# A change to a kernel

A Trainium2 kernel in raw Bass. Each change is traced through the code before it is run; then its result is given, and at the end why.

## The inputs

From the reference program:

~~~python
kernel_name = 'mk_conv_seq_d2_conv_nchw256_r2_c8f706'
~~~

The reference program's inputs, by name, type and shape:

~~~text
x: float32 [4, 128, 32, 32]
L0_conv_tm1_w: float32 [4, 128, 3, 3]
L0_conv_tm1_b: float32 [4]
L0_conv_tr1_w: float32 [2, 128, 3, 3]
L0_conv_tr1_b: float32 [2]
L0_conv_dcn1_w: float32 [128, 128, 3, 3]
L0_conv_bn1_g: float32 [128]
L0_conv_bn1_b: float32 [128]
L0_conv_tm2_w: float32 [4, 128, 3, 3]
L0_conv_tm2_b: float32 [4]
L0_conv_tr2_w: float32 [2, 128, 3, 3]
L0_conv_tr2_b: float32 [2]
L0_conv_dcn2_w: float32 [128, 128, 3, 3]
L0_conv_bn2_g: float32 [128]
L0_conv_bn2_b: float32 [128]
L1_conv_wq: float32 [16, 128]
L1_conv_bq: float32 [16]
L1_conv_wk: float32 [16, 128]
L1_conv_bk: float32 [16]
L1_conv_wv: float32 [128, 128]
L1_conv_bv: float32 [128]
L1_conv_gamma: float32 []
~~~

## The kernel

This version passes the check below. Parts that the changes do not touch are left out, as marked.

~~~python
import concourse.bass as bass
from concourse import mybir
from contextlib import ExitStack
def deform_resblock_attention(nc, x, tm_w, tm_b, tr_w, tr_b, dcn_w, bn_g, bn_b,
                              wq, bq, wk, bk, wv, bv, gamma, out, tables):
    f32, i32, bf16 = mybir.dt.float32, mybir.dt.int32, mybir.dt.bfloat16
    ALU, ACT, AX = mybir.AluOpType, mybir.ActivationFunctionType, mybir.AxisListType
    N, C, H, W = x.shape
    HW = H * W
    PIX = N * HW
    P = 128
    assert N * W == P and C == P
# ... lines 13 to 15 left out
    BANK = 512
    TS = HW // P
    TROWS = P // W
    GTILES = BANK // P
    IGROUPS = TS // GTILES
    GROUPS = N * IGROUPS
    GT = TAPS * GTILES
    ITILES = IGROUPS * GT
    TILES = GROUPS * GT
    DENSE_FROM = TAPS // 2
    DENSE = [2] * GROUPS
    MOST = max(DENSE)
    GATHER = [[k for k in range(TAPS) if not DENSE_FROM <= k < DENSE_FROM + d] for d in DENSE]
    STEPS = [len(taps) for taps in GATHER]
    FIRST = [sum(STEPS[:g]) for g in range(GROUPS + 1)]
    BLOCKS = [(g, s) for g in range(GROUPS) for s in range(STEPS[g])]
    NB = len(BLOCKS)
# ... lines 33 to 39 stand in the diff
    ST_RING = 6
    SEL_RING = 3
    PARTS = 3
    HK = PARTS * W
    ROUND = 12582912.0
    REACH = P - W
    BN_EPS = 1e-5
    D = wq.shape[0]
    LAYERS = 2
    BV = LAYERS * NOFF
    GAM = BV + C
    ROWLEN = GAM + 1
    Q_PARTS = "hhmmhl"
    K_PARTS = "hmhmlh"
    STACK = len(Q_PARTS) * D
    KROWS = STACK + 3
    PART_AT = {part: i * 2 * D for i, part in enumerate("hml")}
    COPIES = len(PART_AT)
    assert COPIES * 2 * D == STACK
    with ExitStack() as ctx:
        def sb(name, shape, dt=f32):
            return ctx.enter_context(nc.sbuf_tensor(name, shape, dt))
        def sem(name):
            return ctx.enter_context(nc.semaphore(name))
        X = sb("X", [P, PIX])
        A = [sb(f"A{l}", [P, PIX]) for l in range(LAYERS)]
# ... lines 66 to 93 left out
        HS = sb("HS", [HK, 2, MOST, 2, BANK], bf16)
        SEL = sb("SEL", [P, QT + 1, P], bf16)
        ST = sb("ST", [P, ST_RING, BANK])
        CTD = sb("CTD", [P, BANK])
        V = sb("V", [P, V_RING, GTILES, C])
        U = sb("U", [P, V_RING, GTILES, C])
        CT = sb("CT", [P, 2, BANK])
# ... lines 101 to 105 left out
        stats = sb("stats", [P, GROUPS, 6])
# ... lines 107 to 118 left out
        qk_T = sb("qk_T", [P, STACK])
        pick = sb("pick", [STACK, 2, STACK], bf16)
        wv_T = sb("wv_T", [P, C])
        cols_row = sb("cols_row", [1, 3, STACK])
        cols = sb("cols", [STACK, 3])
        nmax = sb("nmax", [P, N, TS])
        nmax_r = sb("nmax_r", [P, 2, TS])
        nmax_p = sb("nmax_p", [P, 2, 3, TS], bf16)
        einv = sb("einv", [P, N, TS])
        stacks = sb("stacks", [P, N, 2, HW], bf16)
        yT = ST[:, 0:2, :].rearrange("p r (t c) -> p (r t) c", c=C)
        dcn_nat = [A[1][:, l * C * TAPS:(l + 1) * C * TAPS] for l in range(LAYERS)]
        stack_words = stacks[:].rearrange("p n b k -> p (n b k)").bitcast(f32)
        off_nat = [A[1][0:NOFF, LAYERS * C * TAPS:(LAYERS + 1) * C * TAPS], stack_words[0:NOFF, 0:C * TAPS]]
        stack_tail = stack_words[:, C * TAPS:]
        HX = stack_tail[:, 0:2 * BANK].rearrange("p (r k) -> p r k", r=2)
        HATS = MOST * GTILES * 2 * W
        hatf, hatr = [stack_tail[:, 2 * BANK + j * HATS:2 * BANK + (j + 1) * HATS]
                      .rearrange("p (t a w) -> p t a w", a=2, w=W) for j in range(2)]
        F = A[1]
        probs = A[0][:].rearrange("p (r k) -> p r k", r=4)
        PRING = 4
        qk32 = XT[0:STACK, 0:TS, :].rearrange("p t k -> p (t k)")
        resid = XT[0:STACK, TS:2 * TS, :].rearrange("p t k -> p (t k)")
        pieces = XT[0:STACK, 2 * TS:2 * TS + TS // 2, :].rearrange("p t k -> p (t k)").bitcast(bf16)
        gflat = G[:].rearrange("p a b c -> p (a b c)")
        vT = gflat[:, 0:N * TS * (C + 1)].rearrange("p (n t c) -> p n t c", n=N, t=TS)
        parts = gflat[0:STACK, 5 * HW:5 * HW + HW // 2].bitcast(bf16)
        OUT = gflat[:, 6 * HW:7 * HW].rearrange("p (b k) -> p b k", b=2)
        seli = gflat[:, 0:(QT + 1) * P].bitcast(i32).rearrange("p (q j) -> p q j", j=P)
        bank = [ctx.enter_context(nc.psum_tensor(f"bank{i}", [P, BANK], f32))[:] for i in range(2)]
        pair = [ctx.enter_context(nc.psum_tensor(f"pair{i}", [P, 2 * BANK], f32)) for i in range(3)]
        bank += [pair[2][:, 0:BANK], pair[2][:, BANK:2 * BANK]]
        out_acc = bank[0:3]
# ... lines 153 to 156 left out
        conv_acc = pair[0][:, 0:BANK]
        dense_acc = pair[0][:, BANK:2 * BANK]
        hat_acc = pair[1][:, 0:BANK]
        job_acc = pair[1][:, BANK:2 * BANK]
# ... lines 161 to 203 left out
        misc_free = sem("misc_free")
        first_v = sem("first_v")
# ... lines 206 to 210 left out
        stack_first = sem("stack_first")
        pick_ready = sem("pick_ready")
        keymax_full = sem("keymax_full")
        keymax_free = sem("keymax_free")
        score_full = sem("score_full")
        max_split = sem("max_split")
        stack_full = sem("stack_full")
        expd = sem("expd")
        weighed = sem("weighed")
# ... lines 220 to 246 left out
        AHEAD = 2
        TURN_AT = {n: 2 + 2 * (n - AHEAD) for n in range(AHEAD, N)}
        SUMS_AT = {n: TURN_AT[N - 1] + 2 + 3 * (n - AHEAD) for n in range(AHEAD, N)}
        TURN_FIRST = {at: n for n, at in TURN_AT.items()}
        TURN_SECOND = {at + 1: n for n, at in TURN_AT.items()}
        PRODUCTS = {at: n for n, at in SUMS_AT.items()}
        SUM_X = {at + 1: n for n, at in SUMS_AT.items()}
        SUM_Y = {at + 2: n for n, at in SUMS_AT.items()}
        RELU = {at - 2: n for n, at in TURN_AT.items()}
        POSITIONS = max(SUM_Y) + 1
        WEIGHTS = {6: 1, POSITIONS + 1: 2, POSITIONS + 3: 3}
# ... lines 258 to 264 stand in the diff
            for at, count in enumerate(ROWS[g]):
                done = sum(ROWS[g][:at])
                USED[FIRST[g] - (g > 0) + at] = [(g, y) for y in range(done, done + count)]
        TAP_DONE = {i: (g, y // QT) for i, rows in USED.items() for g, y in rows if y % QT == QT - 1}
        def hat_op(i):
            g, s = BLOCKS[i]
            if g + 1 == GROUPS:
                return None
            return ({2: ("turn", 0), 3: ("spread", 0), 4: ("turn", 1), 6: ("spread", 1)} if g == 0 else
                    {0: ("turn", 0), 2: ("spread", 0), 4: ("turn", 1), 6: ("spread", 1)}).get(s)
        def hats_step(i):
            if i < 2:
                return 1, {0: "split", 1: "last"}[i]
            g, s = BLOCKS[i]
            if g + 2 >= GROUPS:
                return None, None
            return g + 2, {2: "first", 4: "split", 6: "last"}.get(s)
        def casts_step(i):
            if i < 2:
                return 1, {0: "top", 1: "middle"}[i]
            g, s = BLOCKS[i]
            if g + 2 >= GROUPS:
# ... lines 287 to 293 stand in the diff
            return (hat_acc if n < AHEAD else job_acc)[:, 0:TS * TAPS * NOFF]
        def setup_acc(i):
            return pair[0][:, BANK:2 * BANK] if i < 4 else job_acc
        def block_tile(i):
            g, s = BLOCKS[i]
# ... lines 299 to 316 stand in the diff
        def slot_max(n, step):
            return SLOT_MAX[n].get(step, ())
        def misc_jobs(n, step):
            return [job for job in MISC[n].get(step, ()) if job[1] < N]
        LAST_JOBS = [("y", N - 1, half) for half in range(2)]
# ... lines 322 to 360 stand in the diff
            def load_image(n):
                sp.dma_start(X[:, n * HW:(n + 1) * HW], x[n].rearrange("c h w -> c (h w)")).then_inc(x_in[n], 16)
            def load_dcn(m):
                sp.dma_start(dcn_nat[m][:], dcn_w[m].rearrange("o c i j -> o (c i j)")).then_inc(dcnw_in[m], 16)
            def write_table(l, n):
                sp.wait_ge(xt_dve, l * N + n + 1)
                sp.wait_ge(xt_act, l * N + n + 1)
                for s, (dy, dx) in enumerate(CORNERS):
                    first = TABLE_AT[n] + W + 1 - (dy * W + dx)
                    sp.dma_start(tables[min(n, 1)][first:first + HW, s * C:(s + 1) * C].rearrange("(t p) c -> p t c", p=P),
                                 XT[:, n * TS:(n + 1) * TS, :]).then_inc(table_out[l][n], 16)
# ... lines 372 to 404 left out
            for n in range(N):
                for half in range(2):
                    sp.wait_ge(out_ready, n * 2 + half + 1)
                    sp.dma_start(out[n].rearrange("c h w -> c (h w)")[:, half * BANK:(half + 1) * BANK],
# ... lines 409 to 412 left out
        def _(pool):
# ... lines 414 to 432 left out
            for j, held in enumerate((Q_PARTS, K_PARTS)):
                for b, part in enumerate(held):
                    at = PART_AT[part] + j * D
                    last = pool.tensor_copy(pick[:, j, b * D:(b + 1) * D], identb[0:STACK, at:at + D])
            last.then_inc(pick_ready, 1)
            for l in range(LAYERS):
                pool.wait_ge(fill_out, 16 * FILLS)
                for i, (g, s) in enumerate(BLOCKS):
# ... lines 441 to 446 left out
                    for r in range(GTILES):
# ... lines 448 to 450 left out
                        at = block_tile(i) + r
                        pool.indirect_dma_start(
                            G[:, i % UNITS, r, :], None, tables[min(n, 1)][:, :],
                            bass.IndirectOffsetOnAxis(rowi[:, at:at + 1], 0)) \
                            .then_inc(gathered[i % UNITS][r], 16)
            pool.wait_ge(turned_cp[1], NB)
            pool.memset(stacks[STACK:KROWS, :, 0, :], 1.0).then_inc(ones_ready, 1)
            pool.wait_ge(ones_ready, 1)
            pool.memset(vT[:, :, :, C:C + 1], 1.0).then_inc(ones_ready, 1)
            pool.wait_ge(ones_ready, 2)
        @block.scalar
        def _(act):
# ... lines 463 to 468 left out
            for l in range(LAYERS):
                def relu_input(n):
                    if l:
                        own = slice(n * HW, (n + 1) * HW)
                        act.activation(XN[1][:, own], A[0][:, own], ACT.Relu, bias=bn_shift,
                                       scale=bn_scale).then_inc(xn_ready, 1)
                def z_copy(n):
                    act.wait_ge(z_pe, l * N + n + 1)
                    act.copy(ZS[:].rearrange("p x t j -> p t x j"),
                             z_acc(n).rearrange("p (t x j) -> p t x j", t=TS, x=KH)).then_inc(z_act, 1)
                def u_copy(n):
                    act.wait_ge(u_pe, l * N + n + 1)
                    act.copy(US[:].rearrange("p t y j -> p (t y j)"), u_acc).then_inc(u_act, 1)
                def xt_copy(n):
# ... lines 483 to 485 left out
                    act.copy(XT[:, n * TS + 4:(n + 1) * TS, :], turn_acc(n, 1)[:]).then_inc(xt_act, 1)
                def setup(i):
                    act.wait_ge(setup_pe, i + 1)
                    if i == 0:
                        act.copy(off_T[0][:], setup_acc(i)[:, 0:TAPS * NOFF])
                        act.copy(rowb[:, 0:NOFF], setup_acc(i)[:, 128:128 + NOFF])
                    elif i < 7:
                        m, third = divmod(i - 1, 3)
                        k0, k1 = (0, 4, 8, 9)[third:third + 2]
                        act.copy(dcn_T[m][:, k0:k1, :].rearrange("p k o -> p (k o)"), setup_acc(i)[:, 0:(k1 - k0) * P])
                    else:
                        act.copy(off_T[1][:], setup_acc(i)[:, 0:TAPS * NOFF])
                        act.copy(rowb[:, NOFF:ROWLEN], setup_acc(i)[:, 128:128 + ROWLEN - NOFF])
                        act.copy(wv_T[:], setup_acc(i)[:, 384:512])
                        act.copy(cols[:], setup_acc(i)[0:STACK, 60:63])
                        for j in range(2):
                            at = 320 + j * 32
                            act.copy(qk_T[:].rearrange("p (c j d) -> p c j d", j=2, d=D)[:, :, j, :],
                                     setup_acc(i)[:, at:at + D].unsqueeze(1).broadcast_to([P, COPIES, D]))
                    act.drain().then_inc(setup_cp, 1)
                if l:
                    act.wait_ge(norm_ready, 1)
                    act.wait_ge(acc_cp[0], GROUPS)
# ... lines 509 to 535 left out
                def hats_top(g):
# ... lines 537 to 540 left out
                    act.copy(HP[:, g % 2, 0:tiles, :, 0, :].rearrange("p t a w -> p (t a) w"),
                             hatf[:, 0:tiles].rearrange("p t a w -> p (t a) w")).then_inc(hats_high[l], 1)
                def hats_middle(g):
                    act.wait_ge(hats_rest[l], g + 1)
                    tiles = DENSE[g] * GTILES
                    act.copy(HP[:, g % 2, 0:tiles, :, 1, :].rearrange("p t a w -> p (t a) w"),
                             hatr[:, 0:tiles].rearrange("p t a w -> p (t a) w")).then_inc(hats_mid[l], 1)
                def hats_copy(g, j):
                    act.wait_ge(hats_turned[l], TAP0[g] + j + 1)
                    act.copy(HS[:, g % 2, j, :, :].rearrange("q a p -> q (a p)"),
                             hat_acc.bitcast(bf16)[0:HK, :]).then_inc(hs_ready[l], 1)
                def column_copy(g, j):
# ... lines 553 to 556 left out
                    act.copy(HX[:, d % 2, :], hat_acc).then_inc(hx_ready[l], 1)
                def dense_copy(g, j):
# ... lines 559 to 562 left out
                    act.copy(CTD[:], dense_acc).then_inc(dense_cp[l], 1)
                def group_copy(g):
                    act.wait_ge(conv_mm[l], FIRST[g + 1])
                    act.copy(A[l][:, g * BANK:(g + 1) * BANK], conv_acc).then_inc(acc_cp[l], 1)
# ... lines 567 to 576 left out
                for i, (g, s) in enumerate(BLOCKS):
# ... lines 578 to 580 left out
                    act.copy(CT[:, i % 2, :], turn_bank).then_inc(turned_cp[l], 1)
                    if i + 3 < NB:
                        if BLOCKS[i + 3][1] == 0 and BLOCKS[i + 3][0] % IGROUPS == 0:
                            act.wait_ge(wgt_ready, l * N + BLOCKS[i + 3][0] // IGROUPS + 1)
                        scale(i + 3, range(0, GTILES // 2))
                    if i and hat_op(i - 1):
                        what, j = hat_op(i - 1)
                        (hats_copy if what == "turn" else column_copy)(BLOCKS[i - 1][0] + 1, j)
# ... lines 589 to 594 left out
                    made, what = casts_step(i)
                    if what == "top":
                        hats_top(made)
                    if what == "middle":
# ... lines 599 to 609 left out
                group_copy(GROUPS - 1)
                act.wait_ge(var_ready, l + 1)
                act.sqrt(root, veps).then_inc(root_ready, 1)
            act.activation(warm[:], ones[:, 0:1], ACT.Exp)
            act.wait_ge(norm_ready, 2)
            def relu(n):
                for half in range(2):
                    own = slice(n * HW + half * BANK, n * HW + (half + 1) * BANK)
                    act.wait_ge(res_add, 2 * n + half + 1)
                    act.activation(F[:, own], F[:, own], ACT.Relu, bias=bn_shift).then_inc(f_ready, 1)
            def cols_of(half):
                return slice(half * BANK, (half + 1) * BANK) if half is not None else slice(0, HW)
            def misc_copy(job):
                what, n, half = job
                if what == "p":
# ... lines 625 to 627 left out
                    act.activation(qk32[:, cols_of(half)], job_bank(job)[0:STACK], ACT.Identity,
                                   bias=cols[:, 0:1]).then_inc(qk_cp, 1)
                    if n:
                        act.wait_ge(qk_cp, 2 * n + half + 1)
                        act.sem_inc(misc_free, 1)
                if what in "qk" and (n or what == "q"):
                    act.wait_ge(misc_full, JOB[job] + 1)
                    act.copy(stacks[0:STACK, n, "qk".index(what), cols_of(half)],
                             job_bank(job)[0:STACK]).then_inc(stack_ready, 1)
                    if n:
                        act.wait_ge(stack_ready, 2 + 4 * (n - 1) + 2 * "qk".index(what) + half + 1)
                        act.sem_inc(misc_free, 1)
            def high(n, half=None):
                act.wait_ge(qk_cp, 2 * n + (half if half is not None else 1) + 1)
                if n:
                    act.wait_ge(pieces_ready, piece_no(n - 1, 1) + 1)
                act.copy(parts[:, cols_of(half)], qk32[:, cols_of(half)]).then_inc(part_cast, 1)
# ... lines 645 to 654 stand in the diff
                    act.wait_ge(misc_full, JOB["y", n - 1, 1] + 1)
                for t in range(YD, TS):
# ... lines 657 to 672 stand in the diff
                high(0, half)
            for half in range(2):
                middle(0, half)
            for half in range(2):
                misc_copy(("q", 0, half))
            relu(1)
# ... lines 679 to 699 stand in the diff
                    for job in misc_jobs(n, step):
                        misc_copy(job)
                    if n + 1 < N and step == SPLIT + 1:
                        rows_copy(n + 1)
                    high_at, middle_at = (4, 5) if n == 0 else (1, 3)
                    if n + 2 < N and step == high_at:
                        high(n + 2)
                    if n + 2 < N and step == middle_at:
                        middle(n + 2)
                    if n + 1 < N and step == TS - 1:
                        exps(n + 1, 0)
# ... lines 711 to 714 left out
        def _(dve):
            steps = [0]
            def step(instruction):
                steps[0] += 1
                instruction.then_inc(dve_step, 1)
                dve.wait_ge(dve_step, steps[0])
# ... lines 721 to 734 left out
            def tile_range(n0, n1):
                return slice(n0 * ITILES, n1 * ITILES)
            def positions(n0, n1):
                tiles = tile_range(n0, n1)
                off = OFT[:, n0:n1, :, :].rearrange("p n t j -> p j (n t)")
                cur = slice(n0 * TS, n1 * TS)
# ... lines 741 to 743 left out
                dve.tensor_tensor(rowpos[:, :, 0, cur], base[:, :, cur], off[:, 0:4:2], ALU.subtract)
                dve.tensor_copy(rowpos[:, :, 1, cur], base[:, :, cur])
                step(dve.tensor_tensor(rowpos[:, :, 2, cur], base[:, :, cur], off[:, 0:4:2], ALU.add))
                for a in range(2):
# ... lines 748 to 751 left out
                    dve.tensor_tensor(dst[:, 0], src, cross, ALU.subtract)
# ... lines 753 to 755 left out
            def sample_rows(n0, n1):
# ... lines 757 to 762 left out
                for n in range(n0, n1):
                    own = tile_range(n, n + 1)
                    last = dve.tensor_scalar(rowi[:, own], rowf[:, own], float(TABLE_AT[n] + W + 1), None, ALU.add)
                last.then_inc(rows_ready, 1)
            def bilinear_weights(n):
                tiles = tile_range(n, n + 1)
                step(dve.tensor_tensor(dist[:, 0], pos[:, :, tiles], low[:, :, tiles], ALU.subtract))
# ... lines 770 to 779 left out
            for l in range(LAYERS):
# ... lines 781 to 803 left out
                positions(1, AHEAD)
                sample_rows(1, AHEAD)
                dve.wait_ge(wgt_ready, l * N + 1)
                def corner_sums(i):
                    for r in range(GTILES):
                        tile = block_tile(i) + r
                        dve.wait_ge(gathered[i % UNITS][r], gathers(l, i))
                        dve.wait_ge(scaled[l], GTILES * i + r + 1)
                        for corner_no, to in ((1, V), (2, U)):
                            last = dve.scalar_tensor_tensor(
                                to[:, i % V_RING, r, :], G[:, i % UNITS, r, corner_no * C:(corner_no + 1) * C],
# ... lines 815 to 821 stand in the diff
                def hats_first(g):
                    tiles = DENSE[g] * GTILES
                    at = g * GT + DENSE_FROM * GTILES
                    hat2 = hatf[:, 0:tiles].rearrange("p t a w -> p (t a) w")
                    step(dve.tensor_tensor(
                        hatf[:, 0:tiles],
                        pos[:, :, at:at + tiles].rearrange("p a t -> p t a").unsqueeze(3)
                        .broadcast_to([P, tiles, 2, W]),
                        grid_w[:].unsqueeze(1).unsqueeze(1).broadcast_to([P, tiles, 2, W]), ALU.subtract))
                    step(dve.scalar_tensor_tensor(hat2, hat2, -1.0, hat2, ALU.mult, ALU.max))
                    dve.tensor_scalar(hat2, hat2, 1.0, -1.0, ALU.min, ALU.add).then_inc(hats_full[l], 1)
                def hats_split(g):
# ... lines 834 to 836 left out
                    dve.tensor_tensor(hatr[:, 0:tiles].rearrange("p t a w -> p (t a) w"),
                                      hatf[:, 0:tiles].rearrange("p t a w -> p (t a) w"),
                                      HP[:, g % 2, 0:tiles, :, 0, :].rearrange("p t a w -> p (t a) w"),
                                      ALU.subtract).then_inc(hats_rest[l], 1)
                def hats_last(g):
# ... lines 842 to 844 left out
                    dve.tensor_tensor(HP[:, g % 2, 0:tiles, :, 2, :].rearrange("p t a w -> p (t a) w"),
                                      hatr[:, 0:tiles].rearrange("p t a w -> p (t a) w"),
                                      HP[:, g % 2, 0:tiles, :, 1, :].rearrange("p t a w -> p (t a) w"),
                                      ALU.subtract).then_inc(hats_ready[l], 1)
# ... lines 849 to 857 left out
                def group_stats(g):
                    dve.wait_ge(acc_cp[l], g + 1)
                    dve.bn_stats(stats[:, g, :], A[l][:, g * BANK:(g + 1) * BANK]).then_inc(acc_stats[l], 1)
# ... lines 861 to 869 left out
                for i, (g, s) in enumerate(BLOCKS):
# ... lines 871 to 873 left out
                    if more:
                        if BLOCKS[i + 2][1] == 0 and BLOCKS[i + 2][0] % IGROUPS == 0:
                            dve.wait_ge(wgt_ready, l * N + BLOCKS[i + 2][0] // IGROUPS + 1)
# ... lines 877 to 881 left out
                    made, what = hats_step(i)
                    if what == "first":
                        hats_first(made)
                    if what == "split":
                        hats_split(made)
                    if what == "last":
# ... lines 888 to 898 left out
                group_stats(GROUPS - 1)
                dve.wait_ge(acc_stats[l], GROUPS)
# ... lines 901 to 912 left out
                dve.tensor_tensor(bn_shift, bn[l][:, 1:2], mscale, ALU.subtract).then_inc(norm_ready, 1)
            dve.wait_ge(norm_ready, LAYERS)
            dve.wait_ge(acc_cp[1], GROUPS)
            def add_residual(n):
                for half in range(2):
                    own = slice(n * HW + half * BANK, n * HW + (half + 1) * BANK)
                    dve.scalar_tensor_tensor(F[:, own], F[:, own], bn_scale, X[:, own], ALU.mult,
                                             ALU.add).then_inc(res_add, 1)
            def cols_of(half):
                return slice(half * BANK, (half + 1) * BANK) if half is not None else slice(0, HW)
            def take_high(n, half=None):
                at = cols_of(half)
                dve.wait_ge(part_cast, cast_no(n, half or 0) + 1)
                dve.scalar_tensor_tensor(resid[:, at], parts[:, at], cols[:, 1:2], qk32[:, at],
                                         ALU.mult, ALU.add).then_inc(resid_ready, 1)
            def take_middle(n, half=None):
                at = cols_of(half)
                dve.wait_ge(part_cast, cast_no(n, 2 + half if half is not None else 1) + 1)
                if n:
                    dve.wait_ge(misc_full, JOB["k", n - 1, 1] + 1)
                dve.scalar_tensor_tensor(pieces[:, at], parts[:, at], cols[:, 2:3], resid[:, at],
                                         ALU.mult, ALU.add).then_inc(pieces_ready, 1)
            def first_stack(half):
                dve.wait_ge(misc_full, JOB["k", 0, half] + 1)
                dve.tensor_copy(stacks[0:STACK, 0, 1, cols_of(half)],
                                job_bank(("k", 0, half))[0:STACK]).then_inc(stack_first, 1)
            def key_max(n, t):
# ... lines 940 to 956 stand in the diff
                    tiles = min(3, TS - t)
                    sums = out_acc[t // 3][:, 0:tiles * (C + 1)].rearrange("p (t c) -> p t c", c=C + 1)[:, :, C]
                    dve.reciprocal(einv[:, n, t:t + tiles], sums).then_inc(einv_ready, 1)
                dve.wait_ge(einv_ready, 3 * (n + 1))
                for t in range(YD):
                    dve.tensor_scalar(yT[:, t, :], out_tile(t)[:, 0:C], einv[:, n, t:t + 1], None,
                                      ALU.mult).then_inc(y_ready, 1)
            def misc_copy(job):
                what, n, half = job
                if what == "v":
                    dve.wait_ge(misc_full, JOB[job] + 1)
                    dve.tensor_tensor(vT[:, n, 4 * half:4 * half + 4, 0:C],
                                      job_bank(job).rearrange("p (t c) -> p t c", c=C),
                                      rowb[:, BV:BV + C].unsqueeze(1).broadcast_to([P, 4, C]),
                                      ALU.add).then_inc(misc_free if n else first_v, 1)
                if what == "y":
# ... lines 973 to 975 left out
                    dve.scalar_tensor_tensor(OUT[:, half, :], job_bank(job), rowb[:, GAM:GAM + 1],
                                             F[:, n * HW + half * BANK:n * HW + (half + 1) * BANK],
                                             ALU.mult, ALU.add).then_inc(out_ready, 1)
                    dve.wait_ge(out_ready, 2 * n + half + 1)
                    dve.sem_inc(misc_free, 1)
            add_residual(0)
            add_residual(1)
            for half in range(2):
                take_high(0, half)
            for half in range(2):
# ... lines 986 to 1010 stand in the diff
                        split_max(n + 1)
                    for job in misc_jobs(n, at):
                        misc_copy(job)
                    high_at, middle_at = (4, 5) if n == 0 else (2, 4)
                    if n + 2 < N and at == high_at:
                        take_high(n + 2)
                    if n + 2 < N and at == middle_at:
                        take_middle(n + 2)
                    if n + 3 < N and at == 4:
                        add_residual(n + 3)
            normalise(N - 1)
            for job in LAST_JOBS:
                misc_copy(job)
        @block.tensor
        def _(pe):
# ... lines 1026 to 1035 left out
            for l in range(LAYERS):
                def turn_input(n, half):
                    if n >= AHEAD:
                        if half:
                            pe.wait_ge(xt_dve, l * N + n + 1)
                        elif n > AHEAD:
                            pe.wait_ge(xt_act, l * N + n)
                    elif l * N + n:
# ... lines 1044 to 1052 left out
                def products(n, half):
                    if half == 0:
# ... lines 1055 to 1059 left out
                        elif n > AHEAD:
                            pe.wait_ge(off_ready, l * N + n)
                        elif l and n == 0:
# ... lines 1063 to 1085 left out
                def setup(i):
# ... lines 1087 to 1101 left out
                    elif i < SETUPS - 1:
                        m, third = divmod(i - 1, 3)
# ... lines 1104 to 1106 left out
                    else:
                        pe.wait_ge(small_in, 16 * SMALL)
                        pe.wait_ge(consts_dve, 2 + MASKS)
                        for j in range(3):
                            pe.matmul(setup_acc(i)[0:STACK, 60 + j:61 + j], cols_row[:, j, :], ones[:, 0:1],
# ... lines 1112 to 1133 left out
                    turn_input(0, 1)
                    products(0, 0)
                    products(0, 1)
                    sum_x(0)
                    sum_y(0)
                for n in range(1, AHEAD):
                    image_in(n)
                    turn_input(n, 0)
                    turn_input(n, 1)
                    products(n, 0)
                    products(n, 1)
# ... lines 1145 to 1151 stand in the diff
                        pe.wait_ge(corner[l], GTILES * (i + 1))
                    if i:
                        pe.wait_ge(turned_cp[l], i)
                    for r in range(GTILES):
                        to = turn_bank[:, r * P:(r + 1) * P]
                        last = pe.matmul(to, V[:, i % V_RING, r, :], ident, start=True, stop=by_dve, is_transpose=True)
                        if not by_dve:
                            last = pe.matmul(to, U[:, i % V_RING, r, :], ident, start=False, stop=True,
                                             is_transpose=True)
                    last.then_inc(turned[l], 1)
                def turn_hats(g, j):
# ... lines 1163 to 1179 left out
                def spread_rows(g, y):
                    j, t = divmod(y, QT)
# ... lines 1182 to 1187 left out
                def use_dense(g, y):
                    j, t = divmod(y, QT)
# ... lines 1190 to 1203 left out
                def conv(i):
                    g, s = BLOCKS[i]
# ... lines 1206 to 1208 left out
                    pe.matmul(conv_acc, dcn_T[l][:, GATHER[g][s], :], CT[:, i % 2, :], start=(s == 0),
                              stop=(s == STEPS[g] - 1)).then_inc(conv_mm[l], 1)
# ... lines 1211 to 1226 left out
                for i, (g, s) in enumerate(BLOCKS):
# ... lines 1228 to 1249 left out
                    if hat_op(i):
                        what, j = hat_op(i)
                        (turn_hats if what == "turn" else spread_columns)(g + 1, j)
# ... lines 1253 to 1257 left out
            pe.wait_ge(acc_cp[1], GROUPS)
            pe.wait_ge(identb_ready, 1)
            def misc_job(job):
                what, n, half = job
                to = job_bank(job)
                if misc_uses(job) > 0:
                    pe.wait_ge(misc_free, misc_uses(job))
                if what == "p":
                    if n == 1:
                        if half == 0:
                            pe.wait_ge(stack_ready, 2)
                        else:
                            pe.wait_ge(stack_first, 2)
                    pe.wait_ge(f_ready, 2 * n + half + 1)
                    last = pe.matmul(to[0:STACK], qk_T[:], F[:, n * HW + half * BANK:n * HW + (half + 1) * BANK],
                                     start=True, stop=True)
                elif what in "qk":
                    pe.wait_ge(pieces_ready, piece_no(n, half) + 1)
                    last = pe.matmul(to[0:STACK], pick[:, "qk".index(what), :],
                                     pieces[:, half * BANK:(half + 1) * BANK], start=True, stop=True)
                elif what == "v":
                    for j in range(4):
                        at = n * HW + (4 * half + j) * P
                        last = pe.matmul(to[:, j * P:(j + 1) * P], F[:, at:at + P], wv_T[:], start=True, stop=True)
                else:
                    pe.wait_ge(y_ready, n * YD + min(4 * half + 4, YD))
                    if half:
                        pe.wait_ge(y_act, (n + 1) * (TS - YD))
                    last = transposes(to, [yT[:, 4 * half + j, :] for j in range(4)])
                last.then_inc(misc_full, 1)
            def key_scores(n, t):
                if t == 0:
# ... lines 1290 to 1353 stand in the diff
            warm_up(3, misc[:])
            pe.wait_ge(pick_ready, 1)
            for job in FIRST_JOBS[4:]:
                misc_job(job)
            key_scores(0, 0)
            key_scores(0, 1)
# ... lines 1360 to 1397 stand in the diff
                        key_scores(n + 1, t)
                    for job in jobs:
                        misc_job(job)
            for job in LAST_JOBS:
                misc_job(job)
_LAYER = ['tm{}_w', 'tm{}_b', 'tr{}_w', 'tr{}_b', 'dcn{}_w', 'bn{}_g', 'bn{}_b']
_ATTN = ['wq', 'bq', 'wk', 'bk', 'wv', 'bv', 'gamma']
def kernel(**inputs):
    import numpy as _np
    import concourse.bacc as _bacc
    from concourse import mybir as _mybir
# ... lines 1409 to 1427 left out
~~~

## The check

Each version is built for the chip and then run in the instruction-level simulator with its race detector on. The run must end, and the outputs must be finite and agree with the reference within bounds. A version can fail by a data race, a semaphore race, a deadlock, NaN or inf, wrong values, a read of memory that it has not written, or a refusal by the build. The simulator fills memory that was never written with NaN and refuses most reads of bytes that still belong to an earlier tile.

## Change 1, to the kernel above

~~~diff
--- before.py
+++ after.py
@@ -33,7 +33,7 @@
     TAP0 = [sum(DENSE[:g]) for g in range(GROUPS + 1)]
     NT = TAP0[GROUPS]
     QT = TS
-    ADD_STEPS = (1, 3, 5)
+    ADD_STEPS = [(1, 3, 5)] * (GROUPS - 1) + [tuple(range(STEPS[GROUPS - 1]))]
     CORNERS = [(0, 0), (0, 1), (1, 0), (1, 1)]
     UNITS = 4
     V_RING = 4
@@ -258,7 +258,7 @@
         LATE_SETUP = {POSITIONS + 1 + i: 4 + i for i in range(4)}
         SETUPS = 8
         assert POSITIONS < FIRST[3] and max(WEIGHTS) + 3 < FIRST[4]
-        ROWS = [[2, 3, 3, 3, 3, 2] if g == 0 else [2, 2, 2, 2, 3, 3, 2] for g in range(GROUPS)]
+        ROWS = [[2, 3, 3, 3, 3, 2]] + [[2, 2, 2, 2, 3, 3, 2]] * (GROUPS - 2) + [[3, 3, 2, 3, 3, 2]]
         USED = {}
         for g in range(GROUPS):
             assert sum(ROWS[g]) == QT * DENSE[g]
@@ -287,7 +287,7 @@
                 return None, None
             return g + 2, {3: "top", 5: "middle"}.get(s)
         def added(i):
-            return sum(s in ADD_STEPS for g, s in BLOCKS[:i])
+            return sum(s in ADD_STEPS[g] for g, s in BLOCKS[:i])
         def turn_acc(n, half):
             return xt_acc[half] if n < AHEAD else job_acc
         def z_acc(n):
@@ -299,18 +299,17 @@
             return g * GT + GATHER[g][s] * GTILES
         def gathers(l, i):
             return 16 * (l * len(range(i % UNITS, NB, UNITS)) + i // UNITS + 1)
-        HALVES = 2 * TS
         FIRST_JOBS = [("p", 0, 0), ("p", 0, 1), ("v", 0, 0), ("v", 0, 1),
                       ("q", 0, 0), ("k", 0, 0), ("q", 0, 1), ("k", 0, 1)]
         START_JOBS = [("p", 1, 0), ("p", 1, 1)]
-        MISC = {0: {0: (("q", 1, 0), ("q", 1, 1)), 1: (("k", 1, 0), ("k", 1, 1)), 2: (("p", 2, 0),),
+        MISC = {0: {0: (("q", 1, 0), ("q", 1, 1), ("k", 1, 0)), 1: (("k", 1, 1),), 2: (("p", 2, 0),),
                     3: (("p", 2, 1),), 4: (("v", 1, 0),), 5: (("v", 1, 1),),
                     6: (("q", 2, 0), ("q", 2, 1)), 7: (("k", 2, 0), ("k", 2, 1))}}
         for n in range(1, N):
             MISC[n] = {0: (("p", n + 2, 0), ("p", n + 2, 1)), 1: (("v", n + 1, 0),), 2: (("v", n + 1, 1),),
                        3: (("y", n - 1, 0),), 4: (("y", n - 1, 1),), 5: (("q", n + 2, 0), ("q", n + 2, 1)),
                        6: (("k", n + 2, 0), ("k", n + 2, 1))}
-        SLOT_MAX = [{2: (0, 1), 3: (2, 3), 4: (4, 5), 5: (6, 7)},
+        SLOT_MAX = [{1: (0,), 2: (1, 2), 3: (3,), 4: (4, 5), 5: (6, 7)},
                     {0: (0,), 1: (1, 2), 2: (3,), 3: (4, 5), 4: (6,), 5: (7,)},
                     {0: (0, 1), 1: (2, 3), 2: (4,), 3: (5,), 4: (6,), 5: (7,)}, {}]
         SPLIT = 5
@@ -322,39 +321,35 @@
         JOBS = FIRST_JOBS + START_JOBS + [j for n in range(N) for step in range(TS) for j in misc_jobs(n, step)] \
             + LAST_JOBS
         JOB = {job: i for i, job in enumerate(JOBS)}
-        TWO_BANKS = 6
         OWN_BANK = {("q", 0, 0): pair[0][:, 0:BANK], ("k", 0, 0): pair[0][:, BANK:2 * BANK],
                     ("q", 0, 1): out_acc[2][:]}
         for half in range(2):
             OWN_BANK["p", 0, half] = pair[1][:, half * BANK:(half + 1) * BANK]
             OWN_BANK["v", 0, half] = out_acc[half][:]
-        for what in "pqk":
-            OWN_BANK[what, 1, 0] = out_acc[2][:]
+        OWN_BANK["p", 1, 0] = out_acc[2][:]
+        for half in range(2):
+            OWN_BANK["q", 1, half] = pair[0][:, half * BANK:(half + 1) * BANK]
         OWN_BANK["y", N - 1, 1] = pair[1][:, 0:BANK]
         def job_bank(job):
             return OWN_BANK[job] if job in OWN_BANK else misc[:]
         def misc_uses(job):
             uses = JOB[job] - len(FIRST_JOBS)
-            return uses - 1 if uses < TWO_BANKS or job == LAST_JOBS[1] else uses
-        def pass_no(n, j):
-            return j if n == 0 else HALVES + (n - 1) * TS + j
+            if job[:2] == ("q", 1):
+                return 0
+            if job == ("k", 1, 0):
+                return len(START_JOBS)
+            return uses - 1 if job in START_JOBS or job == LAST_JOBS[1] else uses
         def cast_no(n, i):
             return i if n == 0 else 4 + 2 * (n - 1) + i
         def piece_no(n, i=0):
             return i if n == 0 else n + 1
         def max_no(n, t):
-            return (t if t < 4 else t + 1) if n == 0 else TS + 2 + (n - 1) * (TS + 1) + t
-        def rows_no(n, half):
-            return 5 * half + 4 if n == 0 else max_no(n, TS)
-        def prob_slot(n, j):
-            if n == 0:
-                return probs[:, j % HALVES // 2 % PRING, j % 2 * BANK:(j % 2 + 1) * BANK]
-            return probs[:, ((n - 1) * TS + j) % PRING, :]
+            return n * (TS + 1) + t
         YD = 2 * 3
         def out_tile(t):
             return out_acc[t // 3][:, (t % 3) * (C + 1):(t % 3 + 1) * (C + 1)]
         def keymax_pair(n, t):
-            return pair[t % 2 if n == 0 and t < 4 else 0]
+            return pair[t % 2 if n == 0 else 0]
         block = ctx.enter_context(nc.Block())
         @block.sync
         def _(sp):
@@ -645,10 +640,9 @@
             def middle(n, half=None):
                 act.wait_ge(resid_ready, piece_no(n, half) + 1)
                 act.copy(parts[:, cols_of(half)], resid[:, cols_of(half)]).then_inc(part_cast, 1)
-            def rows_copy(n, half=None):
-                act.wait_ge(keymax_full, rows_no(n, half) + 1)
-                act.copy(stacks[STACK:KROWS, n, 1, cols_of(half)], pair[0][STACK:KROWS, cols_of(half)]) \
-                    .then_inc(stack_full, 1)
+            def rows_copy(n):
+                act.wait_ge(keymax_full, max_no(n, TS) + 1)
+                act.copy(stacks[STACK:KROWS, n, 1, :], pair[0][STACK:KROWS, :]).then_inc(stack_full, 1)
             def normalise(n):
                 act.wait_ge(einv_ready, 3 * (n + 1))
                 if n:
@@ -657,16 +651,11 @@
                     act.activation(yT[:, t, :], out_tile(t)[:, 0:C], ACT.Copy,
                                    scale=einv[:, n, t:t + 1]).then_inc(y_act, 1)
             def exps(n, j):
-                i = pass_no(n, j)
+                i = n * TS + j
                 act.wait_ge(score_full, i + 1)
-                if n == 0:
-                    if j >= TS:
-                        act.wait_ge(weighed, j - TS + 1)
-                    act.activation(prob_slot(0, j), pair[1][:, j % 2 * BANK:(j % 2 + 1) * BANK],
-                                   ACT.Exp).then_inc(expd, 1)
-                else:
-                    act.wait_ge(weighed, i - PRING + 1 if n > 1 or j >= PRING else TS + 2 * j + 2)
-                    act.activation(prob_slot(n, j), pair[1][:], ACT.Exp).then_inc(expd, 1)
+                if i >= PRING:
+                    act.wait_ge(weighed, i - PRING + 1)
+                act.activation(probs[:, i % PRING, :], pair[1][:], ACT.Exp).then_inc(expd, 1)
             relu(0)
             for half in range(2):
                 misc_copy(("p", 0, half))
@@ -679,21 +668,14 @@
             for job in START_JOBS:
                 misc_copy(job)
             high(1)
-            rows_copy(0, 0)
+            rows_copy(0)
             exps(0, 0)
+            middle(1)
             for n in range(N):
                 for step in range(TS):
                     if n and step == 0:
                         normalise(n - 1)
-                    if n == 0:
-                        exps(0, 2 * step + 1)
-                        if step == 0:
-                            middle(1)
-                        if step + 1 < TS:
-                            exps(0, 2 * step + 2)
-                        if step == 1:
-                            rows_copy(0, 1)
-                    elif step + 1 < TS:
+                    if step + 1 < TS:
                         exps(n, step + 1)
                     if n == 0 and step == 0:
                         relu(2)
@@ -815,7 +797,7 @@
                                 wgt[:, tile:tile + 1, corner_no], to[:, i % V_RING, r, :], ALU.mult, ALU.add)
                         last.then_inc(corner[l], 1)
                 def add_halves(i):
-                    if BLOCKS[i][1] in ADD_STEPS:
+                    if BLOCKS[i][1] in ADD_STEPS[BLOCKS[i][0]]:
                         dve.wait_ge(corner[l], GTILES * (i + 1))
                         dve.tensor_tensor(V[:, i % V_RING], V[:, i % V_RING], U[:, i % V_RING], ALU.add) \
                             .then_inc(halves_added[l], 1)
@@ -940,17 +922,16 @@
                 dve.wait_ge(keymax_full, max_no(n, t) + 1)
                 dve.tensor_reduce(nmax[:, n, t:t + 1], keymax_pair(n, t)[:], axis=AX.X, op=ALU.max,
                                   negate=True).then_inc(keymax_free, 1)
-            def split_max(n, half=None):
-                own = slice(half * 4, half * 4 + 4) if half is not None else slice(0, TS)
-                dve.wait_ge(keymax_free, n * TS + own.stop)
+            def split_max(n):
+                dve.wait_ge(keymax_free, n * TS + TS)
                 b = n % 2
-                step(dve.tensor_copy(nmax_p[:, b, 0, own], nmax[:, n, own]))
-                step(dve.tensor_tensor(nmax_r[:, b, own], nmax[:, n, own], nmax_p[:, b, 0, own], ALU.subtract))
-                step(dve.tensor_copy(nmax_p[:, b, 1, own], nmax_r[:, b, own]))
-                dve.tensor_tensor(nmax_p[:, b, 2, own], nmax_r[:, b, own], nmax_p[:, b, 1, own],
+                step(dve.tensor_copy(nmax_p[:, b, 0, :], nmax[:, n, :]))
+                step(dve.tensor_tensor(nmax_r[:, b, :], nmax[:, n, :], nmax_p[:, b, 0, :], ALU.subtract))
+                step(dve.tensor_copy(nmax_p[:, b, 1, :], nmax_r[:, b, :]))
+                dve.tensor_tensor(nmax_p[:, b, 2, :], nmax_r[:, b, :], nmax_p[:, b, 1, :],
                                   ALU.subtract).then_inc(max_split, 1)
             def normalise(n):
-                dve.wait_ge(weighed, pass_no(n + 1, 0))
+                dve.wait_ge(weighed, (n + 1) * TS)
                 if n:
                     dve.wait_ge(misc_full, JOB["y", n - 1, 1] + 1)
                 for t in range(0, TS, 3):
@@ -986,25 +967,19 @@
                 take_middle(0, half)
             for half in range(2):
                 first_stack(half)
-            for t in range(4):
+            for t in range(TS):
                 key_max(0, t)
-            split_max(0, 0)
+            split_max(0)
             for half in range(2):
                 misc_copy(("v", 0, half))
             take_high(1)
-            key_max(0, 4)
             for n in range(N):
                 for at in range(TS):
                     if n and at == 0:
                         normalise(n - 1)
                     if n == 0 and at == 0:
                         take_middle(1)
-                        key_max(0, 5)
-                        key_max(0, 6)
                         add_residual(2)
-                    if n == 0 and at == 1:
-                        key_max(0, 7)
-                        split_max(0, 1)
                     for t in slot_max(n, at):
                         key_max(n + 1, t)
                     if n + 1 < N and at == SPLIT:
@@ -1145,7 +1120,7 @@
                     sum_x(n)
                     sum_y(n)
                 def turn(i):
-                    by_dve = BLOCKS[i][1] in ADD_STEPS
+                    by_dve = BLOCKS[i][1] in ADD_STEPS[BLOCKS[i][0]]
                     if by_dve:
                         pe.wait_ge(halves_added[l], added(i + 1))
                     else:
@@ -1290,64 +1265,51 @@
                     pe.wait_ge(stack_ready, 2 + 4 * n)
                     pe.wait_ge(stack_first, 1)
                     if n:
-                        pe.wait_ge(stack_full, n + 1)
-                elif n or t > 4:
+                        pe.wait_ge(stack_full, n)
+                elif n:
                     pe.wait_ge(keymax_free, n * TS + t)
-                elif t == 4:
-                    pe.wait_ge(stack_first, 2)
-                    pe.wait_ge(stack_full, 1)
                 elif t > 1:
                     pe.wait_ge(keymax_free, t - 1)
+                    if t == 4:
+                        pe.wait_ge(stack_first, 2)
                 for half in range(2):
                     last = pe.matmul(keymax_pair(n, t)[:, half * BANK:(half + 1) * BANK],
                                      stacks[0:STACK, n, 1, t * P:(t + 1) * P],
                                      stacks[0:STACK, n, 0, half * BANK:(half + 1) * BANK], start=True, stop=True)
                 last.then_inc(keymax_full, 1)
-            def max_rows(n, half=None):
-                pe.wait_ge(max_split, half + 1 if n == 0 else n + 2)
-                for t in range(4 * half, 4 * half + 4) if n == 0 else range(TS):
+            def max_rows(n):
+                pe.wait_ge(max_split, n + 1)
+                for t in range(TS):
                     last = pe.matmul(pair[0][STACK:KROWS, t * P:(t + 1) * P], nmax_p[:, n % 2, :, t], identb[:],
                                      start=True, stop=True)
                 last.then_inc(keymax_full, 1)
             def scores(n, j):
-                i = pass_no(n, j)
-                if j == 0 or n == 0 and j == TS:
-                    pe.wait_ge(stack_full, n + 2 if n or j else 1)
+                i = n * TS + j
+                if j == 0:
+                    pe.wait_ge(stack_full, n + 1)
                     pe.wait_ge(ones_ready, 2)
-                if n:
+                if i:
                     pe.wait_ge(expd, i)
-                    for half in range(2):
-                        last = pe.matmul(pair[1][:, half * BANK:(half + 1) * BANK],
-                                         stacks[0:KROWS, n, 0, j * P:(j + 1) * P],
-                                         stacks[0:KROWS, n, 1, half * BANK:(half + 1) * BANK], start=True, stop=True)
-                else:
-                    if j > 1:
-                        pe.wait_ge(expd, j - 1)
-                    half, tile = divmod(j, TS)
-                    last = pe.matmul(pair[1][:, j % 2 * BANK:(j % 2 + 1) * BANK],
-                                     stacks[0:KROWS, 0, 0, tile * P:(tile + 1) * P],
-                                     stacks[0:KROWS, 0, 1, half * BANK:(half + 1) * BANK], start=True, stop=True)
+                for half in range(2):
+                    last = pe.matmul(pair[1][:, half * BANK:(half + 1) * BANK],
+                                     stacks[0:KROWS, n, 0, j * P:(j + 1) * P],
+                                     stacks[0:KROWS, n, 1, half * BANK:(half + 1) * BANK], start=True, stop=True)
                 last.then_inc(score_full, 1)
             def weigh(n, j, half):
-                pe.wait_ge(expd, pass_no(n, j) + 1)
-                tile = j % TS
-                if n == 0:
-                    half = j // TS
-                    if j == 0:
-                        pe.wait_ge(first_v, 2)
-                    if j == TS:
-                        pe.wait_ge(misc_free, TWO_BANKS)
+                pe.wait_ge(expd, n * TS + j + 1)
+                if n == 0 and j == 0:
+                    pe.wait_ge(first_v, 2)
+                    pe.wait_ge(misc_free, len(START_JOBS))
                 for t in range(half * 4, half * 4 + 4):
                     if n and j == 0:
                         if t < YD:
                             pe.wait_ge(y_ready, (n - 1) * YD + (t // 3 + 1) * 3)
                         else:
                             pe.wait_ge(y_act, n * (TS - YD))
-                    at = t % 4 if n == 0 else t
                     last = pe.matmul(out_acc[t // 3][:, (t % 3) * (C + 1):(t % 3 + 1) * (C + 1)],
-                                     prob_slot(n, j)[:, at * P:(at + 1) * P], vT[:, n, tile, :],
-                                     start=(tile == 0 and t % 3 == 0), stop=(tile == TS - 1), skip_group_check=True)
-                if half or n == 0:
+                                     probs[:, (n * TS + j) % PRING, t * P:(t + 1) * P], vT[:, n, j, :],
+                                     start=(j == 0 and t % 3 == 0), stop=(j == TS - 1), skip_group_check=True)
+                if half:
                     last.then_inc(weighed, 1)
             for job in FIRST_JOBS[:4]:
                 misc_job(job)
@@ -1360,38 +1322,24 @@
             for i, job in enumerate(START_JOBS):
                 key_scores(0, 2 + i)
                 misc_job(job)
-            max_rows(0, 0)
+            for t in range(4, TS):
+                key_scores(0, t)
+            max_rows(0)
             scores(0, 0)
-            key_scores(0, 4)
             for n in range(N):
                 for step in range(TS):
                     maxes = list(slot_max(n, step))
                     jobs = list(misc_jobs(n, step))
-                    if n == 0:
-                        scores(0, 2 * step + 1)
-                        weigh(0, 2 * step, 0)
-                    else:
-                        if step + 1 < TS:
-                            scores(n, step + 1)
-                        if step == 0 and jobs:
-                            misc_job(jobs.pop(0))
-                        weigh(n, step, 0)
+                    if step + 1 < TS:
+                        scores(n, step + 1)
+                    if jobs[1:] and (n or step):
+                        misc_job(jobs.pop(0))
+                    weigh(n, step, 0)
                     if n + 1 < N and step == TS - 1:
                         scores(n + 1, 0)
-                    if n == 0 and step < 2:
-                        key_scores(0, (5, 7)[step])
                     if maxes:
                         key_scores(n + 1, maxes.pop(0))
-                    if n == 0:
-                        if step + 1 < TS:
-                            scores(0, 2 * step + 2)
-                        weigh(0, 2 * step + 1, 0)
-                        if step == 0:
-                            key_scores(0, 6)
-                        if step == 1:
-                            max_rows(0, 1)
-                    else:
-                        weigh(n, step, 1)
+                    weigh(n, step, 1)
                     if n + 1 < N and step == SPLIT + 1:
                         max_rows(n + 1)
                     for t in maxes:
~~~

### Trace

1. The diff, hunk by hunk.
 - `ADD_STEPS` becomes a per-group tuple. It decides V/U addition on DVE, `halves_added` and `by_dve`.
 - `ROWS` gets a six-entry list for the last group. It touches `USED`, `TAP_DONE`.
 - `added(i)`, `add_halves` and `turn` index `ADD_STEPS` by group.
 - `MISC[0]`: `("k", 1, 0)` moves to step 0, `("k", 1, 1)` stays alone in step 1. `SLOT_MAX[0]` now starts at step 1.
 - `OWN_BANK`: p(1,0) in `out_acc[2]`; q(1,0), q(1,1) in the two banks of `pair[0]`; k(1,·) in `misc`. `misc_uses` is rewritten around `misc_free`.
 - `max_no`, `keymax_pair`, `rows_copy`, `exps`, `split_max`, `normalise`: image 0 loses its half-column passes. Semaphores `keymax_full`, `keymax_free`, `stack_full`, `expd`, `weighed`, `max_split`.
 - ACT and DVE start-up: all eight `key_max(0, t)` and one `split_max(0)` come before the main loop; `middle(1)` moves ahead of it.
 - PE: `key_scores`, `max_rows`, `scores`, `weigh` and the main loop are made uniform over images, with a conditional early `misc_job(jobs.pop(0))`.

2. Sizes. `TS // 2` against `4 * half`, `BANK = 512` and `HW` covering two banks give HW = 1024, TS = 8, W = 32, N = 4, IGROUPS = 2, GROUPS = 8. `GATHER` leaves 7 taps per group, so NB = 56.

3. Dense rows. Does the new list meet the assertion `sum(ROWS[g]) == QT * DENSE[g]`? 3+3+2+3+3+2 = 16 = 8·2. For g = 7, FIRST[7] - 1 = 48, so entries fall on blocks 48 to 53. Row 7 ends at block 50 and row 15 at block 53. The second tap's rows begin at block 51, while `hat_op` issues its column spread at block 48 (g = 6, s = 6). Group 0 already has two taps three blocks apart. The bodies of `spread_rows` and `use_dense` are left out; nothing printed fails here.

4. `ADD_STEPS`. Can `turn(i)` wait for an addition that never comes? In group 7 every s from 0 to 6 is in the tuple; DVE increments `halves_added[l]` once per such block and `added(i + 1)` counts the same blocks: 3·7 = 21 before group 7, then 22 to 28. With `by_dve` the V transpose has `start=True, stop=True` and U is skipped, so U is counted once. The increment is on the addition itself. The call site of `add_halves` is left out, but its condition matches.

5. Start-up of attention on PE. FIRST jobs, then `key_scores(0, 0)`, `(0, 1)`, then `key_scores(0, 2)`, p(1,0), `key_scores(0, 3)`, p(1,1), then tiles 4 to 7, `max_rows(0)`, `scores(0, 0)`.
 Tile t uses `pair[t % 2]`. Tile 2 waits `keymax_free >= 1`, so tile 0 is reduced; tile 7 waits 6, so tile 5 is. At t = 4 `stack_first >= 2` covers k columns 512 onward. Is `pair[1]` free for tile 1? It held p(0,·), which ACT read before the q(0,·) products could exist, and `key_scores(0, 0)` waits `stack_ready >= 2`. Is `pair[0]`'s second bank, holding k(0,0), read? `stack_first >= 1` closes that.

6. `max_rows(0)` waits `max_split >= 1`; `split_max(0)` waits `keymax_free >= 8`. Both pairs are therefore free. `keymax_full` then reaches 9, and `rows_copy(0)` waits `max_no(0, 8) + 1` = 9. `scores(0, 0)` waits `stack_full >= 1`. No cycle here: DVE's eight `key_max` calls precede its `split_max(0)`, and none waits for a later PE instruction.

7. q(1,·) in `pair[0]`, with `misc_uses` = 0, so no wait. Can the write meet a reader? They are issued after `scores(0, 0)` passed `stack_full >= 1`, so ACT has read the max rows, and `max_split >= 1` showed all eight reductions done. The next writer of `pair[0]` is `key_scores(1, 0)`, which waits `stack_ready >= 6`, so q(1,·) would have been copied. No bank conflict.

8. `misc_free` counts. Job numbers: p(1,0) = 8, p(1,1) = 9, q(1,0) = 10, q(1,1) = 11, k(1,0) = 12, k(1,1) = 13, p(2,0) = 14. k(1,0) waits 2, the releases of p(1,0) and p(1,1). k(1,1) waits 13 - 8 = 5: p, p, q, q, k(1,0). p(2,0) waits 6. ACT makes all of these releases, in order, so each value has one meaning. `weigh(0, 0, 0)` waits `misc_free >= 2`, so p(1,0) has left `out_acc[2]`; `first_v >= 2` covers the other two banks.

9. PE loop, n = 0, step 0. `maxes` = [], `jobs` = [q(1,0), q(1,1), k(1,0)]. `scores(0, 1)` waits `expd >= 1`. The condition `jobs[1:] and (n or step)` is false, so nothing is popped. Both halves of `weigh` are issued, then all three jobs. ACT copies them; `stack_ready`, which stood at 2 from q(0,0) and q(0,1), reaches 5 after k(1,0).

10. PE loop, n = 0, step 1. `maxes` = [0] from the new `1: (0,)`, `jobs` = [k(1,1)]. `scores(0, 2)` is issued. `jobs[1:]` is empty, so k(1,1) is not popped. `weigh(0, 1, 0)` is issued. Then comes `key_scores(n + 1, maxes.pop(0))`, that is `key_scores(1, 0)`.
 Its first wait is `pe.wait_ge(stack_ready, 2 + 4 * n)` with n = 1: 6. Who supplies the sixth increment? ACT's `act.copy(stacks[0:STACK, n, "qk".index(what), cols_of(half)], ...)` increments per q or k job; its own check for k(1,1) is 2 + 0 + 2 + 1 + 1 = 6, so the sixth is the copy of k(1,1).

11. Can that copy happen first? `misc_copy` for k(1,1) waits `misc_full >= JOB[job] + 1` = 14. `misc_full` is incremented by PE's `last.then_inc(misc_full, 1)` in each `misc_job`. At this point PE has issued jobs 0 to 12, so it stands at 13. k(1,1) is issued only by `for job in jobs: misc_job(job)` at the end of step 1, behind the blocked `key_scores(1, 0)`. PE's own stream holds the wait in front of the instruction that would satisfy it.
 Could some other increment fill the sixth count? k(0,·) uses `stack_first`, and image 2's q and k are issued at steps 6 and 7. The unprinted lines in the p branch cannot add to it without upsetting the internal waits 3, 4, 5, 6. The cycle stands: PE waits for ACT's copy, ACT waits for PE's job.

12. Does the same happen for later images? For n = 1, `key_scores(2, 0)` at step 0 waits `stack_ready >= 10`; k(2,0) and k(2,1) were issued at step 7 of n = 0. For n = 2, image 3's jobs are issued at steps 5 and 6 of n = 1. Only image 1 has the reversed order.

13. Other places, briefly. `exps` uses i = n·8 + j and waits `weighed >= i - 3`, matching a ring of four; `normalise` waits (n+1)·8, matching one `weighed` increment per second half. These counts agree.

14. Weighing. The dense-row, bank and `misc_free` changes close on printed lines. The deadlock of steps 10 and 11 is met on every schedule, since both sides are program order on one queue plus single-source semaphores. The run stops at image 0, step 1, before any output is written. The forecast is a hang.

Verdict before the run: it deadlocks (chance of passing: 3 in 100).

### Result

The version deadlocked.

~~~text
DeadlockException: Deadlock detected!
simulate(): machine quiescent with 18 timeline(s) still parked — deadlock:
  core 0 I-11716: parked on SemWait { wait: SyncWait { sync_type: semaphore, id: 182, ant_name: Some("stack_ready"), wait_mode: sem_ge_imm, wait_value: Some(6), wait_reg: None }, receive_overhead_ns: 12 }
  core 0 I-12376: parked on SemWait { wait: SyncWait { sync_type: semaphore, id: 96, ant_name: Some("barrier_Pool_Activation_PE_DVE_SP_gather"), wait_mode: sem_ge_imm, wait_value: Some(4), wait_reg: None }, receive_overhead_ns: 8 }
  core 0 I-129: parked on SemWait { wait: SyncWait { sync_type: semaphore, id: 195, ant_name: Some("out_ready"), wait_mode: sem_ge_imm, wait_value: Some(1), wait_reg: None }, receive_overhead_ns: 0 }
  core 0 I-4707: parked on SemWait { wait: SyncWait { sync_type: semaphore, id: 175, ant_name: Some("misc_full"), wait_mode: sem_ge_imm, wait_value: Some(14), wait_reg: None }, receive_overhead_ns: 8 }
  core 0 I-8206: parked on SemWait { wait: SyncWait { sync_type: semaphore, id: 185, ant_name: Some("keymax_full"), wait_mode: sem_ge_imm, wait_value: Some(10), wait_reg: None }, receive_overhead_ns: 7 }
[cut]
~~~

## Trying a fix

Steps 10 and 11 found it: PE's `stack_ready` wait for 6 is `key_scores(1, 0)`, and `misc_full` 14 is ACT's wait for k(1,1), queued behind it. `keymax_full` 10 is DVE's `key_max(1, 0)`. Popping k(1,1) early keeps the new `SLOT_MAX`.

~~~diff
--- before.py
+++ after.py
@@ -1333,5 +1333,5 @@
                     if step + 1 < TS:
                         scores(n, step + 1)
-                    if jobs[1:] and (n or step):
+                    if jobs[1:] and (n or step) or (n, step) == (0, 1):
                         misc_job(jobs.pop(0))
                     weigh(n, step, 0)
~~~

At image 0, step 1, PE issues k(1,1) before `key_scores(1, 0)`. Its `misc_free` wait for 5 is met by ACT's step 0 copies, and ACT needs only `scores(0, 2)`, already issued, before it copies k(1,1). Job order and every count stay as they were; later images are untouched. The deadlock may have hidden a race in the attention work behind it, or wrong values, notably in the left-out dense-row lines. The printed waits close, so passing is likely. Chance of passing: 85 in 100.

The patched version passed the check.

The pass confirms that issuing k(1,1) ahead of `key_scores(1, 0)` removes the deadlock in the simulator; the patched version was not run on a chip. The patch cures the fault and keeps the new `SLOT_MAX`. It gives up only k(1,1)'s later place: the first `weigh` of step 1 now queues behind that job's waits.

## Why change 1 failed

The code decides this: a wait stands before its only producer on one queue, here through ACT's copy. The guard `if jobs[1:] and (n or step):` does not pop a one-entry list. The earlier kernel began `SLOT_MAX[0]` at step 2, after k(1,1) was issued.

A chip would hang too (not run): the Trainium skill says PE reorders only LDWEIGHTS and names unsatisfiable semaphore waits as a cause of hangs.

The trace in hindsight. The forecast was right. Steps 10 and 11 decided it; the wait values they derive are the parked ones, each one above the counts 5 (step 9) and 13 (step 11) that the trace says were reached.

Step 14 is false in "The dense-row, bank and `misc_free` changes close on printed lines": step 3 itself records that "The bodies of `spread_rows` and `use_dense` are left out", so the dense-row change did not close on print.

Step 11 reasoned about the left-out lines of the p branch; the park on `stack_ready` bears it out. The patched version's pass settles step 3's doubt for the simulator, since it keeps the new `ROWS` and `ADD_STEPS`. The trace named no second fault, and the run showed none.

To carry over. When a job table and a consumer table are shifted between steps of one engine's loop, list that engine's issue order for each changed step and check that the job feeding a wait, here through another engine's copy, is issued before the wait, including when its list has a single entry.
